# Prologue rescheduling: new order of the projection, remainder, spread, turn, value and key visits, with half of the query-weight bound moved to the scalar engine

A Trainium2 kernel in raw Bass, reviewed for correctness before it was run.

## The reference

~~~python
import numpy as np
import jax
import jax.numpy as jnp
def _softmax(x, axis=-1):
    return jax.nn.softmax(x, axis=axis)
def _gelu(x):
    return jax.nn.gelu(x, approximate=True)
def _silu(x):
    return jax.nn.silu(x)
def _sigmoid(x):
    return jax.nn.sigmoid(x)
def _layernorm(x, axis=-1, eps=1e-05):
    m = jnp.mean(x, axis=axis, keepdims=True)
    v = jnp.var(x, axis=axis, keepdims=True)
    return (x - m) / jnp.sqrt(v + eps)
def _scatter_add(tgt, idx, src, axis=0):
    return tgt.at[idx].add(src)
def _segment_sum(src, seg, n):
    return jax.ops.segment_sum(src, seg, n)
kernel_name = 'mk_flamingo_gated_d1_seqx_r2_0164e8'
def setup_inputs(seed: int=0):
    np.random.seed(seed)
    _w = jnp.asarray
    def _rec_inputs():
        import jax
        import jax.numpy as jnp
        _rk = jax.random.key(seed)
        x = -0.0003929 + 0.9999 * jax.random.normal(jax.random.fold_in(_rk, 1), (4, 2048, 512), jnp.float32)
        _lenS = 2048 - jax.random.randint(jax.random.fold_in(_rk, 7), (4,), 0, max(1, 2048 // 4) + 1, jnp.int32)
        _lenS2 = 77 - jax.random.randint(jax.random.fold_in(_rk, 8), (4,), 0, max(1, 77 // 4) + 1, jnp.int32)
        _ctx_768P = jax.random.normal(jax.random.fold_in(_rk, 11), (4, 16, 384), jnp.float32)
        _ctx_768c = jax.random.dirichlet(jax.random.fold_in(_rk, 511), 0.3 * jnp.ones((16,), jnp.float32), (4, 77))
        _ctx_768t = jnp.einsum('bsk,bkd->bsd', _ctx_768c, _ctx_768P)
        _ctx_768t = _ctx_768t * jax.lax.rsqrt(jnp.mean(jnp.square(_ctx_768t)) + 1e-12) * 0.953939
        ctx_768 = 2.09791e-05 + 1.00001 * (_ctx_768t + 0.3 * jax.random.normal(jax.random.fold_in(_rk, 611), (4, 77, 384), jnp.float32))
        _g = jax.random.normal(jax.random.fold_in(_rk, 9001), (2, 1), jnp.float32)
        _g = jnp.sign(_g) * jnp.maximum(jnp.abs(_g), 1.0) + (_g == 0) * 1.0
        g_xattn = _g[0]
        g_ffn = _g[1]
        return (x, ctx_768, g_xattn, g_ffn)
    x, ctx_768, g_xattn, g_ffn = _rec_inputs()
    def _L0_xattn_setup():
        import jax, jax.numpy as jnp
        import numpy as np
        HEADS = 16
        DIM_HEAD = 64
        SCALE = DIM_HEAD ** (-0.5)
        key = jax.random.key(seed)
        ks = jax.random.split(key, 7)
        B, SQ, SKV, QD, CD, ID = (4, 2048, 512, 512, 384, HEADS * DIM_HEAD)
        s = lambda d: 1.0 / np.sqrt(d)
        return {'x': jax.random.normal(ks[0], (B, SQ, QD), jnp.float32), 'context': jax.random.normal(ks[1], (B, SKV, CD), jnp.float32), 'Wq': jax.random.normal(ks[2], (QD, ID), jnp.float32) * s(QD), 'Wk': jax.random.normal(ks[3], (CD, ID), jnp.float32) * s(CD), 'Wv': jax.random.normal(ks[4], (CD, ID), jnp.float32) * s(CD), 'Wo': jax.random.normal(ks[5], (ID, QD), jnp.float32) * s(ID), 'bo': jnp.zeros((QD,), jnp.float32)}
    _L0_xattn_all = _L0_xattn_setup()
    _L0_xattn_in = {k: v for k, v in _L0_xattn_all.items() if k in ('Wq', 'Wk', 'Wv', 'Wo', 'bo')}
    del _L0_xattn_all
    def _L0_ffn_setup():
        import jax, jax.numpy as jnp
        import numpy as np
        NUM_OPS, B, T, D = (8, 8, 256, 512)
        key = jax.random.key(seed)
        k1, k2, k3, k4 = jax.random.split(key, 4)
        x = jax.random.normal(k1, (B, T, D), dtype=jnp.float32)
        W = jax.random.normal(k2, (NUM_OPS, D, D), dtype=jnp.float32) * 0.02
        b = jnp.zeros((NUM_OPS, D), dtype=jnp.float32)
        logits = 0.001 * jax.random.normal(k3, (NUM_OPS,), dtype=jnp.float32)
        u = jax.random.uniform(k4, (NUM_OPS,), dtype=jnp.float32, minval=1e-06, maxval=1.0 - 1e-06)
        return {'x': x, 'W': W, 'b': b, 'logits': logits, 'u': u}
    _L0_ffn_all = _L0_ffn_setup()
    _L0_ffn_in = {k: v for k, v in _L0_ffn_all.items() if k in ('W', 'b', 'logits', 'u')}
    del _L0_ffn_all
    return {'x': x, 'ctx_768': ctx_768, 'g_xattn': g_xattn, 'g_ffn': g_ffn, 'L0_xattn_Wq': _L0_xattn_in['Wq'], 'L0_xattn_Wk': _L0_xattn_in['Wk'], 'L0_xattn_Wv': _L0_xattn_in['Wv'], 'L0_xattn_Wo': _L0_xattn_in['Wo'], 'L0_xattn_bo': _L0_xattn_in['bo'], 'L0_ffn_W': _L0_ffn_in['W'], 'L0_ffn_b': _L0_ffn_in['b'], 'L0_ffn_logits': _L0_ffn_in['logits'], 'L0_ffn_u': _L0_ffn_in['u']}
def reference(x, ctx_768, g_xattn, g_ffn, L0_xattn_Wq, L0_xattn_Wk, L0_xattn_Wv, L0_xattn_Wo, L0_xattn_bo, L0_ffn_W, L0_ffn_b, L0_ffn_logits, L0_ffn_u):
    import jax
    import jax.numpy as jnp
    def _L0_xattn_ref(x, context, Wq, Wk, Wv, Wo, bo):
        import jax, jax.numpy as jnp
        import numpy as np
        HEADS = 16
        DIM_HEAD = 64
        SCALE = DIM_HEAD ** (-0.5)
        b, sq, _ = x.shape
        def split_heads(t):
            return t.reshape(b, -1, HEADS, DIM_HEAD).transpose(0, 2, 1, 3)
        q = split_heads(x @ Wq)
        k = split_heads(context @ Wk)
        v = split_heads(context @ Wv)
        sim = jnp.einsum('bhid,bhjd->bhij', q, k) * SCALE
        attn = jax.nn.softmax(sim, axis=-1)
        out = jnp.einsum('bhij,bhjd->bhid', attn, v)
        out = out.transpose(0, 2, 1, 3).reshape(b, sq, HEADS * DIM_HEAD)
        return out @ Wo + bo
    def _L0_ffn_ref(x, W, b, logits, u):
        import jax, jax.numpy as jnp
        import numpy as np
        NUM_OPS, B, T, D = (8, 8, 256, 512)
        gumbel = -jnp.log(-jnp.log(u))
        idx = jnp.argmax(jax.nn.log_softmax(logits) + gumbel)
        out = jnp.einsum('btd,de->bte', x, W[idx]) + b[idx]
        return out
    x = x + jnp.tanh(g_xattn[0]) * _L0_xattn_ref(_layernorm(x, axis=-1), ctx_768, L0_xattn_Wq, L0_xattn_Wk, L0_xattn_Wv, L0_xattn_Wo, L0_xattn_bo)
    x = x + jnp.tanh(g_ffn[0]) * _L0_ffn_ref(_layernorm(x, axis=-1), L0_ffn_W, L0_ffn_b, L0_ffn_logits, L0_ffn_u)
    return x
_drawn_inputs = setup_inputs
def setup_inputs(seed=0):
    import zlib
    import numpy as np
    out = dict(_drawn_inputs(seed))
    spreads = {'L0_xattn_bo': (0.0, 0.1), 'L0_ffn_b': (0.0, 0.1)}
    factors = {}
    for name, (base, spread) in spreads.items():
        noise = np.random.default_rng([zlib.crc32(name.encode()), seed]).standard_normal(out[name].shape)
        drawn = base * np.exp(spread * noise) if base else spread * noise
        out[name] = jnp.asarray(drawn.astype(out[name].dtype))
    for name, factor in factors.items():
        out[name] = (out[name] * factor).astype(out[name].dtype)
    return out
~~~

## The kernel before

This version passed the check below.

Parts that the change does not touch are left out, as marked.

~~~python
from contextlib import ExitStack
import concourse.bass as bass
from concourse import mybir
ALU = mybir.AluOpType
ACT = mybir.ActivationFunctionType
AX = mybir.AxisListType
F32 = mybir.dt.float32
F16 = mybir.dt.float16
U32 = mybir.dt.uint32
P = 128
HEADS = 16
DH = 64
EPS = 1e-5
FOLD_BITS = 7
XN_BITS = 8
PROB_BITS = 14
WF_BITS = 12
FLOOR = 1e-15
def flamingo_layer(nc, x, ctx_in, g_xattn, g_ffn, wq, wk, wv, wo, bo, ffn_w, ffn_b, logits, u, out):
    B, SQ, D = x.shape
    _, J, CD = ctx_in.shape
    ID = HEADS * DH
    HJ = HEADS * J
    NOPS = ffn_w.shape[0]
    KT = D // P
    CT = CD // P
    HP = ID // P
    BJ = B * J
    JS = J - 1
    HS = HEADS * JS
    BS = B * JS
    NQ = SQ // P
    NC = -(-HJ // P)
    PW = 2 * J
    CORE = DH
    REST = J - CORE
    MAIN = HEADS * CORE // P
    BODY = (NC - 1) * P
    TAIL = HJ - BODY
    TH = TAIL // 2
    LOW = NC * P
    KEYS = 2 * NC * P
    SIDE = 4 * P
    FOURS = HP // 2
    assert BODY == (MAIN + 1) * P and TAIL % 2 == 0 and TAIL + TH <= P
    HB = 512 // J
    BANKS = [(h, min(h + HB, HEADS)) for h in range(0, HEADS, HB)]
    NT = B * NQ
    RING = 2 * B
    FIRST = 6
    LOOPS = (NT - 2 - FIRST) // RING
    HD = D // 2
    PAIRS = NT // 2 - 1
    PRODUCTS = 7
    assert B == 4 and D == 512 and len(BANKS) == 3 and (NT - 2 - FIRST) % RING == 0
    with ExitStack() as stack:
        def sb(name, shape, dt=F32):
            return stack.enter_context(nc.sbuf_tensor(name, shape, dt))
        def sem(name):
            return stack.enter_context(nc.semaphore(name))
# ... lines 61 to 66 left out
        A_WORDS = B * HJ
# ... lines 68 to 84 left out
        MAIN_WORDS = B * 2 * MAIN * D // 2
# ... lines 86 to 130 left out
        kT = c.take(HP * BS).rearrange("p (h n) -> p h n", h=HP)
        wqT = c.take(HP * D).rearrange("p (h n) -> p h n", h=HP)
        k_stage = [c.take(2 * BS).rearrange("p (e n) -> p e n", e=2),
                   at(D + HP * BJ, 2 * BS).rearrange("p (e n) -> p e n", e=2)]
        assert c.at <= x2T_at and D + HP * BJ + 2 * BS <= RING * D
        free = x2T_at + KT * D
        v_stage = [at(start, 2 * D).rearrange("p (e n) -> p e n", e=2) for start in (x2T_at, free)]
        side_stage = [at(start, B * HEADS * REST).rearrange("p (b n) -> p b n", b=B) for start in (x2T_at + 2 * D, free)]
        assert free + 2 * D <= 16592 - D and 2 * D + B * HEADS * REST <= KT * D
        pick_area = sb("pick_area", [P, 88])
        pick, pick_idx = pick_area[0:1, 0:80], pick_area[0:1, 80:88].bitcast(U32)
        cst = sb("cst", [P, 32])
        stats = sb("stats", [P, 64])
        red = sb("red", [P, 64])
        VV, WO, KK, WQ, WF = range(5)
        FROM = [0, 6, 11, 16, 19]
        PARTS = [5, 4, 4, 2, 1]
        amax, top, pow2, rcp = red[:, 24:29], red[:, 29:34], red[:, 34:39], red[:, 39:44]
        scale_v, scale_q, scale_f, back_o = red[:, 44:45], red[:, 45:46], red[:, 46:47], red[:, 47:48]
        def part_of(m, n):
            return red[:, FROM[m] + n:FROM[m] + n + 1]
        def parts_of(m):
            return red[:, FROM[m]:FROM[m] + PARTS[m] + 1]
        exp_scale, o_scale, f_scale = cst[:, 0:1], cst[:, 1:2], cst[:, 2:3]
        gates, gate_in = cst[:, 4:6], cst[:, 6:8]
        neg_half, eps, neg_one = cst[:, 8:9], cst[:, 9:10], cst[:, 13:14]
        nexp_scale, rcp_bo, bo_scale = cst[:, 10:11], cst[:, 11:12], cst[:, 12:13]
        rsum = cst[:, 16:32]
        bn1, mv1, rstd1, ve1, nm1, nmean1 = stats[:, 0:6], stats[:, 6:8], stats[:, 8:9], stats[:, 9:10], stats[:, 10:11], stats[:, 11:12]
        bn2, mv2, rstd2, ve2 = stats[:, 12:18], stats[:, 18:20], stats[:, 20:21], stats[:, 21:22]
        mx, sums = stats[:, 24:40], stats[:, 40:56]
        nmx = red[:, 48:64]
        banks = stack.enter_context(nc.psum_tensor("banks", [P, 8, 512], F32))
        S_BANKS = 4
# ... lines 165 to 231 left out
        GROUPS = 4
# ... lines 233 to 240 left out
        def operand(i):
            g, j = ((0, 0), (0, 1), (2, 0), (1, 0), (3, 0), (1, 1), (2, 1))[i]
            return group_place(g)[:, :, j]
        def lone_bank(n, half):
            return banks[:, 2 * (n - 2 * PAIRS) + half, 0:HD]
        AS_LOADED, AS_SUMMED = (0, 1, 6), (4, 3, 2, 5)
# ... lines 247 to 250 left out
        PIECES = [(0, 2), (2, 3)]
        EARLY = BANKS[1][1] * CORE // P
# ... lines 253 to 265 left out
        def steps(eng, step):
            for n in range(FIRST):
                step(0, n)
            with eng.Fori(0, LOOPS) as o:
                for n in range(RING):
                    step(*tile(o, FIRST, n))
            for n in range(FIRST + LOOPS * RING, NT + 2):
                step(*tile(0, 0, n))
        UNITS = KT * HP
        VALUES = B * FOURS
        ROUND = [0, 4, 6, 2]
        STAGED_VALUES = [3, 6, 9, 12, 14]
        STAGED_KEYS = [3, 7, 11, 15, 19, 23, 30]
        V_GROUPS = [(0, 2), (2, 4), (4, 6), (6, 7), (7, 8)]
        PROJECT, REMAINDER, VALUE, SPREAD, TURN, KEY, PASS = range(7)
        VISITS = [(PROJECT, 0), (PROJECT, 1), (PROJECT, 2), (REMAINDER, 0), (VALUE, 0), (PROJECT, 3), (REMAINDER, 1), (VALUE, 1),
                  (SPREAD, 0), (TURN, 0), (REMAINDER, 2), (VALUE, 2), (REMAINDER, 3), (KEY, 0), (KEY, 1), (VALUE, 3), (TURN, 1),
                  (PASS, 0), (KEY, 2), (KEY, 3), (VALUE, 4), (PASS, 1), (KEY, 4), (KEY, 5), (VALUE, 5), (TURN, 2), (KEY, 6), (KEY, 7), (VALUE, 6),
                  (KEY, 8), (KEY, 9), (VALUE, 7), (TURN, 3), (KEY, 10), (KEY, 11), (VALUE, 8), (KEY, 12), (KEY, 13), (VALUE, 9),
                  (KEY, 14), (KEY, 15)]
        for n in range(10, VALUES):
            VISITS += [(VALUE, n)] + [(KEY, v) for v in (16 + (n - 10) * 8 // 6, 17 + (n - 10) * 8 // 6) if v < 16 + (n - 9) * 8 // 6]
        VISITS += [(KEY, v) for v in range(UNITS - HP, UNITS)]
        assert [n for kind, n in VISITS if kind == KEY] == list(range(UNITS))
        assert sorted(ROUND[VISITS.index((KEY, v)) % len(ROUND)] for v in (UNITS - HP, UNITS - HP + 1)) == [0, 2]
        def place_of(kind, n=0):
            return VISITS.index((kind, n))
        def pair_of(kind, n=0):
            return ROUND[place_of(kind, n) % len(ROUND)]
        def visited_last(place):
            last = place - len(ROUND)
            return visited_last(last) if last >= 0 and VISITS[last][0] == PASS else last
        LAST_FOLDED = (1, 2, 3, 0)
# ... lines 299 to 337 left out
        def _(sp):
            for n in range(2):
                half = slice(n * B // 2, (n + 1) * B // 2)
                sp.dma_start(ctx_raw[:, half, :], ctx_in[half, :, :].rearrange("b j n -> j b n")).then_inc(ctx_loaded[n], 16)
            for k in range(CT):
                sp.dma_start(wv_raw[:, k, :], wv[k * P:(k + 1) * P, :]).then_inc(wv_loaded[k], 16)
            sp.dma_start(pick[0:1, 0:NOPS], logits.rearrange("(a n) -> a n", a=1)).then_inc(small_loaded, 16)
            sp.dma_start(pick[0:1, 8:8 + NOPS], u.rearrange("(a n) -> a n", a=1)).then_inc(small_loaded, 16)
            for n, gate in enumerate((g_xattn, g_ffn)):
                sp.dma_start(gate_in[:, n:n + 1], gate.rearrange("(a n) -> a n", a=1).to_broadcast([P, 1])).then_inc(gates_loaded, 16)
            sp.dma_start(room_b, bo.rearrange("(a n) -> a n", a=1).to_broadcast([P, D])).then_inc(bo_loaded, 16)
            for n in range(4):
                rows = slice(n * HP // 4, (n + 1) * HP // 4)
# ... lines 351 to 355 left out
            op = sp.value_load(pick_idx[0:1, 0:1], min_val=0, max_val=NOPS - 1)
            sp.dma_start(wf_raw, ffn_w[bass.ds(op, 1), :, :].rearrange("o (k p) n -> p (o k) n", p=P)).then_inc(wf_loaded, 16)
            for n in range(2):
                rows = slice(n * KT // 2, (n + 1) * KT // 2)
                sp.dma_start(wq_raw[:, rows, :], wq.rearrange("(k p) n -> p k n", p=P)[:, rows, :]).then_inc(wq_loaded[n], 16)
            sp.dma_start(xr[:, 0, :], x[0, 0:P, :]).then_inc(x_loaded[0], 16)
            def due(semaphore, count):
# ... lines 363 to 381 left out
            for t in range(KT):
                sp.wait_ge(side_lo, 4 * (t + 1))
                sp.dma_start_transpose(vw_side[:, t].rearrange("p b c n -> p (b c) n"),
                                       sides[:, t].rearrange("p b n -> p (b n)")).then_inc(side_turned, 16)
            sp.wait_ge(bo_ready, 3)
            sp.wait_ge(side_turned, 16 * KT)
            for b in range(B):
                for s in range(2):
                    sp.dma_start(vw_side[TAIL + TH:TAIL + TH + 1, :, b, 2 * s + 1, :],
                                 bo_split[0:1, s, :].rearrange("p (t n) -> p t n", t=KT)).then_inc(bo_set, 16)
            sp.wait_ge(v_folded, 4 * VALUES)
            sp.dma_start(xr[:, 1, :], x[1, 0:P, :]).then_inc(x_loaded[1], 16)
# ... lines 394 to 493 left out
        def _(pool):
# ... lines 495 to 527 left out
            def value_split(n):
# ... lines 529 to 532 left out
                pool.wait_ge(v_stage_hi, m + 1)
                nc.gpsimd.tensor_tensor(value_chunks(n, 1), value, value_chunks(n, 0), ALU.subtract).then_inc(v_stage_lo, 1)
            def key_split(v):
                k, h = key_unit(v)
# ... lines 537 to 540 left out
                pool.wait_ge(k_stage_hi, n + 1)
                nc.gpsimd.tensor_tensor(pair_of_heads(k, 1, h), value, pair_of_heads(k, 0, h), ALU.subtract).then_inc(k_stage_lo, 1)
            for kind, n in VISITS:
                if kind == REMAINDER:
# ... lines 545 to 558 left out
            def weights_summed():
# ... lines 560 to 562 left out
                pool.wait_ge(p_lo, 4)
                nc.gpsimd.tensor_tensor(t1, b12, b11, ALU.subtract).then_inc(wf_summed, 1)
                pool.wait_ge(wf_summed, 1)
                nc.gpsimd.tensor_tensor(b12, b22, b12, ALU.subtract).then_inc(wf_summed, 1)
                pool.wait_ge(s_done, 2 * len(BANKS))
                nc.gpsimd.tensor_tensor(t2, b22, t1, ALU.subtract).then_inc(wf_summed, 1)
                pool.wait_ge(wf_summed, 3)
                pool.wait_ge(x_lo, 2)
                nc.gpsimd.tensor_tensor(t4, b21, t2, ALU.subtract).then_inc(wf_summed, 1)
            def step(o, m):
                on, mn = tile(o, m, 2)
# ... lines 574 to 581 left out
                if valid(o2) and m % 2 == 1 and paired(o2, m2):
                    pair = nth_pair(o2, m2, GROUPS)
                    left, right = slice(0, HD), slice(HD, D)
                    if positive(o2, m2, 2):
                        pool.wait_ge(x2_lo, pair)
                    nc.gpsimd.tensor_tensor(room_c, room_b[:, left], room_b[:, right], ALU.add).then_inc(x2_summed, 1)
                    pool.wait_ge(x2_summed, pair + 1)
                    nc.gpsimd.tensor_tensor(room_b[:, left], room_a[:, left], room_b[:, left], ALU.subtract).then_inc(x2_summed, 1)
                    pool.wait_ge(x2_summed, pair + 2)
                    pool.wait_ge(x2_lo, pair + 1)
                    nc.gpsimd.tensor_tensor(room_a[:, left], room_c, room_a[:, left], ALU.subtract).then_inc(x2_summed, 1)
                    pool.wait_ge(x2_summed, pair + 3)
                    nc.gpsimd.tensor_tensor(room_a[:, right], room_a[:, right], room_a[:, left], ALU.subtract).then_inc(x2_summed, 1)
                if valid(o2):
                    if is_tile(o2, m2, 0):
# ... lines 597 to 606 left out
        def _(act):
# ... lines 608 to 612 left out
            act.wait_ge(pick_step, 2)
            nc.scalar.activation(pick[0:1, 24:32], pick[0:1, 16:24], ACT.Exp, accum_out=pick[0:1, 32:33]).then_inc(pick_step, 1)
            act.wait_ge(pick_step, 3)
            nc.scalar.activation(pick[0:1, 33:34], pick[0:1, 32:33], ACT.Ln).then_inc(pick_step, 1)
# ... lines 617 to 624 left out
                    act.wait_ge(xT_turned, nth(o1, m1, 16))
                    act.wait_ge(p_lo, nth(o1, m1, 4) - 4)
                nc.scalar.activation(xn_place(o1, m1), xr[:, m1, :], ACT.Identity, bias=nm1, scale=rstd1).then_inc(xn_ready, 1)
            def x_high(o1, m1):
                act.wait_ge(xn_ready, nth(o1, m1) + 1)
                if positive(o1, m1, 1):
                    act.wait_ge(xT_turned, nth(o1, m1, 16))
                nc.scalar.activation(xs[:, 0, :], xn_place(o1, m1), ACT.Copy, scale=2.0 ** XN_BITS).then_inc(x_hi, 1)
            for h0, h1 in V_GROUPS:
                act.wait_ge(v_done, h1)
                nc.scalar.copy(vT[:, h0:h1, :], banks[:, h0:h1, 0:BJ]).then_inc(v_copied, 1)
            def copy_k(n):
                act.wait_ge(k_done, 2 * n + 2)
                nc.scalar.copy(kT[:, 2 * n:2 * n + 2, :],
                               banks[:, pair_of(PROJECT, n):pair_of(PROJECT, n) + 2, 0:BS]).then_inc(k_copied, 1)
            copy_k(0)
            act.wait_ge(scale_v_ready, 1)
            act.wait_ge(v_copied, len(V_GROUPS))
            nc.scalar.activation(vT[:, 5:HP, :], vT[:, 5:HP, :], ACT.Copy, scale=scale_v).then_inc(v_scaled_end, 1)
            def side_copied(t):
                act.wait_ge(side_done, 2 * (t + 1))
                if t == 0:
                    act.wait_ge(parts_ready[WF], 1)
                if t >= 2:
                    act.wait_ge(side_lo, 4 * (t - 1))
                for e in range(2):
                    place = side_stage[t % 2].rearrange("p b (i e m) -> p b i e m", i=FOURS, e=2)[:, :, :, e, :]
                    value = banks[:, pair_of(REMAINDER, t) + e, 0:B * HP * REST].rearrange("p (b i m) -> p b i m", b=B, i=FOURS)
                    nc.scalar.copy(place, value).then_inc(side_staged, 1)
            def value_high(n):
                first = pair_of(VALUE, n)
                act.wait_ge(v_folded, 4 * (n + 1))
                if n >= VALUES - FOURS:
                    act.wait_ge(side_turned, 16 * KT)
                if staged(n):
                    m = staged_before(n)
                    if m == 1:
                        act.wait_ge(side_lo, 4 * KT)
                    if m >= 2:
                        act.wait_ge(v_stage_lo, m - 1)
# ... lines 665 to 669 left out
                first = pair_of(KEY, v)
                act.wait_ge(a_done, 2 * (v + 1))
                if key_staged(v):
                    n = key_staged_before(v)
                    if n >= 2:
                        act.wait_ge(k_stage_lo, n - 1)
                    nc.scalar.copy(k_stage[n % 2], banks[:, first:first + 2, 0:BS]).then_inc(k_staged, 1)
                else:
                    nc.scalar.copy(pair_of_heads(k, 0, h), pair_banks(first)).then_inc(a_hi, 1)
            def copy_q(n):
                first = pair_of(TURN, n)
                act.wait_ge(wqT_done, 2 * n + 2)
                act.wait_ge(scale_q_ready, 1)
                nc.scalar.activation(wqT[:, 2 * n:2 * n + 2, :], banks[:, first:first + 2, :], ACT.Copy, scale=scale_q).then_inc(wqT_copied[n % 2], 1)
            for kind, n in VISITS:
                if kind == PROJECT and n > 0:
                    copy_k(n)
                if kind == REMAINDER:
                    side_copied(n)
                if kind == VALUE:
                    value_high(n)
                if kind == KEY:
                    key_high(n)
                if kind == TURN and n % 2 == 1:
                    copy_q(n)
                if (kind, n) == (VALUE, 2):
                    x_normalized(0, 0)
                if (kind, n) == (REMAINDER, 3):
                    x_high(0, 0)
            act.wait_ge(exp_scale_ready, 2)
            def exponentials(o, m, k):
                h0, h1 = BANKS[k]
                act.wait_ge(nmx_ready, nth(o, m, len(BANKS)) + k + 1)
# ... lines 703 to 705 left out
                for h in range(h0, h1):
                    place = place_of_head(h)
                    nc.scalar.activation(probs_of(place, place + 1), s_heads(m, k)[:, h - h0, :], ACT.Exp,
                                         bias=nmx[:, h:h + 1], scale=exp_scale, accum_out=sums[:, place:place + 1]).then_inc(exp_done, 1)
            def probs_high(o, m, n):
                h0, h1 = heads_of(PIECES[n])
# ... lines 712 to 751 left out
            def weights_high(places):
# ... lines 753 to 756 left out
                for i in places:
                    if i == 4:
                        act.wait_ge(wf_summed, 4)
                    part = (b11, b21, t2, b12, t1, t4, b22)[i]
                    nc.scalar.activation(wf_split[:, i, 0], part, ACT.Copy, scale=scale_f).then_inc(wf_hi, 1)
            def step(o, m):
                o1, m1 = tile(o, m, 1)
# ... lines 764 to 800 left out
        def _(dve):
# ... lines 802 to 804 left out
            dve.wait_ge(pick_step, 1)
            nc.vector.tensor_scalar(shifted_logits, draw_logits, pick[0:1, 34:35], None, ALU.subtract).then_inc(pick_step, 1)
            dve.wait_ge(pick_step, 6)
            nc.vector.tensor_scalar(pick[0:1, 56:64], shifted_logits, pick[0:1, 33:34], None, ALU.subtract).then_inc(pick_step, 1)
            dve.wait_ge(pick_step, 7)
            nc.vector.tensor_tensor(pick[0:1, 64:72], pick[0:1, 56:64], pick[0:1, 48:56], ALU.subtract).then_inc(pick_step, 1)
            dve.wait_ge(pick_step, 8)
            nc.vector.max(pick[0:1, 72:80], pick[0:1, 64:72]).then_inc(pick_step, 1)
            dve.wait_ge(pick_step, 9)
            nc.vector.max_index(pick_idx[0:1, :], pick[0:1, 72:80], pick[0:1, 64:72]).then_inc(idx_ready, 1)
            def part(m, n, data):
                return nc.vector.tensor_reduce(part_of(m, n), data, AX.XY, ALU.max, apply_absolute_value=True).then_inc(parts_ready[m], 1)
            def largest(m):
                dve.wait_ge(parts_ready[m], PARTS[m])
                nc.vector.reduce_max(amax[:, m:m + 1], parts_of(m), AX.X).then_inc(amax_ready[m], 1)
            def power_of_two(m, bank, at=0):
# ... lines 821 to 835 left out
            def value_part(n):
                dve.wait_ge(v_copied, n + 1)
                part(VV, n, vT[:, V_GROUPS[n][0]:V_GROUPS[n][1], :])
            def key_part(n):
                dve.wait_ge(k_copied, n + 1)
                part(KK, n, kT[:, 2 * n:2 * n + 2, :])
            dve.wait_ge(floor_set, 1)
            for n in range(4):
                dve.wait_ge(wo_loaded[n], 16)
                part(WO, n, wo_raw[:, n * HP // 4:(n + 1) * HP // 4, :])
            largest(WO)
            dve.wait_ge(bo_loaded, 16)
            nc.vector.tensor_reduce(bo_scale, room_b, AX.X, ALU.max, apply_absolute_value=True).then_inc(bo_parts, 1)
            dve.wait_ge(bo_parts, 1)
            nc.vector.tensor_scalar(bo_scale, bo_scale, FLOOR, None, ALU.max).then_inc(bo_parts, 1)
            dve.wait_ge(bo_parts, 2)
            nc.vector.tensor_scalar(bo_scale.bitcast(U32), bo_scale.bitcast(U32), 0x7F800000, None, ALU.bitwise_and).then_inc(bo_parts, 1)
            dve.wait_ge(bo_parts, 3)
            nc.vector.reciprocal(rcp_bo, bo_scale).then_inc(bo_parts, 1)
            value_part(0)
            value_part(1)
            value_part(2)
            power_of_two(WO, 2)
            value_part(3)
            value_part(4)
            largest(VV)
            power_of_two(VV, 3)
            dve.wait_ge(pow_step[WO], 3)
            dve.wait_ge(pow_step[VV], 3)
            nc.vector.scalar_tensor_tensor(out=scale_v, in0=rcp[:, VV:VV + 1], scalar=2.0 ** FOLD_BITS, in1=rcp[:, WO:WO + 1],
                                           op0=ALU.mult, op1=ALU.mult).then_inc(bo_parts, 1)
            dve.wait_ge(bo_parts, 5)
            nc.vector.tensor_scalar(rcp_bo, rcp_bo, 2.0 ** PROB_BITS, scale_v, ALU.mult, ALU.min).then_inc(bo_parts, 1)
            dve.wait_ge(bo_parts, 6)
            nc.vector.tensor_copy(scale_v, rcp_bo).then_inc(scale_v_ready, 1)
            dve.wait_ge(scale_v_ready, 1)
            for h0, h1 in ((0, 1), (1, 2), (2, 5)):
                nc.vector.tensor_scalar(vT[:, h0:h1, :], vT[:, h0:h1, :], scale_v, None, ALU.mult).then_inc(v_scaled, 1)
            def value_low(n):
                if staged(n):
                    return
                first = pair_of(VALUE, n)
                dve.wait_ge(vw_hi, highs_after(n))
                nc.vector.tensor_tensor(value_chunks(n, 1), banks[:, first:first + 2, :], value_chunks(n, 0), ALU.subtract).then_inc(vw_lo, 1)
            def key_low(v):
                if key_staged(v):
# ... lines 882 to 887 left out
                nc.vector.tensor_tensor(pair_of_heads(k, 1, h), pair_banks(pair_of(KEY, v)), pair_of_heads(k, 0, h),
                                        ALU.subtract).then_inc(a_lo, 1)
            def copy_q(n):
                first = pair_of(TURN, n)
                dve.wait_ge(wqT_done, 2 * n + 2)
                dve.wait_ge(scale_q_ready, 1)
                nc.vector.tensor_scalar(wqT[:, 2 * n:2 * n + 2, :], banks[:, first:first + 2, :], scale_q, None, ALU.mult).then_inc(wqT_copied[0], 1)
            def scales():
                back = 2.0 ** -FOLD_BITS
                nc.vector.tensor_scalar(scale_f, rcp[:, WF:WF + 1], 2.0 ** WF_BITS, None, ALU.mult).then_inc(scale_f_ready, 1)
                nc.vector.scalar_tensor_tensor(out=exp_scale, in0=pow2[:, KK:KK + 1], scalar=back * 2.0 ** -XN_BITS * DH ** -0.5,
                                               in1=pow2[:, WQ:WQ + 1], op0=ALU.mult, op1=ALU.mult).then_inc(exp_scale_ready, 1)
                nc.vector.reciprocal(back_o, scale_v).then_inc(o_scale_ready, 1)
                dve.wait_ge(gate_ready, 1)
                nc.vector.scalar_tensor_tensor(out=f_scale, in0=pow2[:, WF:WF + 1], scalar=2.0 ** (-WF_BITS - XN_BITS),
                                               in1=gates[:, 1:2], op0=ALU.mult, op1=ALU.mult).then_inc(f_scale_ready, 1)
                dve.wait_ge(exp_scale_ready, 1)
                nc.vector.tensor_scalar(nexp_scale, exp_scale, -1.0, None, ALU.mult).then_inc(exp_scale_ready, 1)
                dve.wait_ge(o_scale_ready, 1)
                nc.vector.scalar_tensor_tensor(out=o_scale, in0=back_o, scalar=2.0 ** -PROB_BITS, in1=gates[:, 0:1],
                                               op0=ALU.mult, op1=ALU.mult).then_inc(o_scale_ready, 1)
            dve.wait_ge(wf_loaded, 16)
            part(WF, 0, wf_raw)
            largest(WF)
            key_part(0)
            key_part(1)
            nc.vector.tensor_scalar(room_b, room_b, scale_v, None, ALU.mult).then_inc(bo_ready, 1)
            dve.wait_ge(bo_ready, 1)
            nc.vector.tensor_copy(bo_split[0:1, 0, :], room_b[0:1, :]).then_inc(bo_ready, 1)
            dve.wait_ge(bo_ready, 2)
            nc.vector.tensor_tensor(bo_split[0:1, 1, :], room_b[0:1, :], bo_split[0:1, 0, :], ALU.subtract).then_inc(bo_ready, 1)
            for kind, n in VISITS:
                if kind == VALUE:
                    value_low(n)
                if kind == KEY:
                    key_low(n)
                if kind == TURN and n % 2 == 0:
                    copy_q(n)
                if kind == PROJECT and n >= 2:
                    key_part(n)
                if (kind, n) == (PROJECT, 2):
                    for half in range(2):
                        dve.wait_ge(wq_loaded[half], 16)
                        part(WQ, half, wq_raw[:, half * KT // 2:(half + 1) * KT // 2, :])
                    largest(WQ)
                if (kind, n) == (PROJECT, 3):
                    largest(KK)
                if kind == SPREAD:
                    first = pair_of(SPREAD)
                    power_of_two(KK, first)
                    power_of_two(WQ, first + 1)
                    dve.wait_ge(pow_step[KK], 3)
                    dve.wait_ge(pow_step[WQ], 3)
                    nc.vector.scalar_tensor_tensor(out=scale_q, in0=rcp[:, KK:KK + 1], scalar=2.0 ** FOLD_BITS, in1=rcp[:, WQ:WQ + 1],
                                                   op0=ALU.mult, op1=ALU.mult).then_inc(scale_q_ready, 1)
                    power_of_two(WF, first, P)
                if (kind, n) == (PROJECT, 3):
                    x_moments(0, 0)
                    dve.wait_ge(x_stats, 1)
                    x_variance()
                if (kind, n) == (KEY, 1):
                    x_low(0, 0)
                if (kind, n) == (KEY, 12):
                    scales()
                if (kind, n) == (KEY, 24):
                    x_moments(0, 1)
                if (kind, n) == (KEY, 25):
                    dve.wait_ge(x_stats, 2)
                    x_variance()
            NB = len(BANKS)
            def maxima(o, m, k):
                h0, h1 = BANKS[k]
                dve.wait_ge(s_done, nth(o, m, NB) + k + 1)
                nc.vector.reduce_max(mx[:, h0:h1], s_heads(m, k), AX.X).then_inc(mx_ready, 1)
                dve.wait_ge(mx_ready, nth(o, m, NB) + k + 1)
                nc.vector.tensor_scalar(nmx[:, h0:h1], mx[:, h0:h1], nexp_scale, None, ALU.mult).then_inc(nmx_ready, 1)
            def softmax(o, m, n):
                h0, h1 = heads_of(PIECES[n])
# ... lines 966 to 968 left out
                dve.wait_ge(rsum_ready, nth(o, m, 2) + n + 1)
                nc.vector.tensor_tensor(values, values, factors.unsqueeze(2).to_broadcast([P, h1 - h0, J]), ALU.mult).then_inc(p_ready, 1)
            def probs_low(o, m, n):
                h0, h1 = heads_of(PIECES[n])
# ... lines 973 to 979 left out
            def attention_sum(o, m):
# ... lines 981 to 983 left out
                nc.vector.scalar_tensor_tensor(out=xr[:, m, :], in0=o_ps, scalar=o_scale, in1=xr[:, m, :],
                                               op0=ALU.mult, op1=ALU.add).then_inc(x2_ready, 1)
                dve.wait_ge(x2_ready, nth(o, m) + 1)
                nc.vector.bn_stats(bn2, xr[:, m, :]).then_inc(x2_stats, 1)
            def x2_variance(o, m):
                nc.vector.bn_aggr(mv2, bn2).then_inc(x2_var, 1)
            def x2_normalized(o, m):
# ... lines 991 to 993 left out
                elif positive(o, m, 2):
                    dve.wait_ge(x2_lo, nth_pair(o, m, GROUPS) - (1 if m % 2 == 0 else 2))
                nc.vector.tensor_scalar(room_b if m % 2 else room_a, xr[:, m, :], mv2[:, 0:1], rstd2, ALU.subtract, ALU.mult).then_inc(x2n_ready, 1)
            def group_low(g, value, last=False):
                stage = group_stage(g, last)
# ... lines 999 to 1006 left out
            def corner_low():
                dve.wait_ge(corner_hi, 1)
                nc.vector.scalar_tensor_tensor(out=corner_split[:, 1], in0=corner_raw, scalar=scale_f, in1=corner_split[:, 0],
                                               op0=ALU.mult, op1=ALU.subtract).then_inc(corner_lo, 1)
            def added(o, m, i):
                part = (chain, side_sum, chain, cross, chain, cross, chain)[i]
# ... lines 1013 to 1024 left out
                if i == 4:
                    dve.wait_ge(f_added, nth_pair(o, m, PRODUCTS) + i)
                nc.vector.scalar_tensor_tensor(out=half, in0=part, scalar=f_scale, in1=half, op0=ALU.mult, op1=ALU.add).then_inc(f_added, 1)
            def lone_output(n, half):
                o, m = tile(0, 0, n)
                cols = slice(half * HD, (half + 1) * HD)
                dve.wait_ge(f_lone, 2 * (n - 2 * PAIRS) + half + 1)
                dve.wait_ge(x2b_ready, n + 1)
                nc.vector.scalar_tensor_tensor(out=xr[:, m, cols], in0=lone_bank(n, half), scalar=f_scale, in1=xr[:, m, cols],
                                               op0=ALU.mult, op1=ALU.add).then_inc(out_ready, 1)
            def weights_low(places, highs):
                (b11, b12), (b21, b22) = wf_quarter
                t1, t2, t4 = wf_sum
                for n, i in enumerate(places):
                    part = (b11, b21, t2, b12, t1, t4, b22)[i]
                    dve.wait_ge(wf_hi, highs + n + 1)
                    nc.vector.scalar_tensor_tensor(out=wf_split[:, i, 1], in0=part, scalar=scale_f, in1=wf_split[:, i, 0],
                                                   op0=ALU.mult, op1=ALU.subtract).then_inc(wf_lo, 1)
            def last_steps():
                pair, left, last = tile(0, 0, NT - 4), tile(0, 0, NT - 2), tile(0, 0, NT - 1)
# ... lines 1045 to 1131 left out
        def _(pe):
# ... lines 1133 to 1136 left out
            def spread(m, bank, at=0):
                pe.wait_ge(amax_ready[m], 1)
                nc.tensor.transpose(banks[:, bank, at:at + P], amax[:, m:m + 1].to_broadcast([P, P]), ident).then_inc(amax_spread[m], 1)
            def keep_running(count, bank=HP - 1):
                for _ in range(count):
                    nc.tensor.transpose(banks[:, bank, 0:P], ident, ident)
            def keep_warm(count, bank=HP - 1):
                folded = a_split[0][:, 0, 0, :]
                for _ in range(count):
# ... lines 1146 to 1155 left out
            for k in range(CT):
                pe.wait_ge(wv_loaded[k], 16)
                for h in range(HP):
                    mm = nc.tensor.matmul(banks[:, h, 0:BJ], wv_raw[:, k, h * P:(h + 1) * P], ctxT[:, k, :],
                                          start=k == 0, stop=k == CT - 1)
                    if k == CT - 1:
                        mm.then_inc(v_done, 1)
            def keys_of(h):
                if h == 0:
                    pe.wait_ge(ctxT_shifted, B)
                if h % (HP // 2) == 0:
                    pe.wait_ge(wk_loaded[h // (HP // 2)], 16)
                for k in range(CT):
                    mm = nc.tensor.matmul(banks[:, pair_of(PROJECT, h // 2) + h % 2, 0:BS], wk_raw[:, k, h * P:(h + 1) * P], ctxT_from_last[:, k, :],
                                          start=k == 0, stop=k == CT - 1)
                mm.then_inc(k_done, 1)
            def query_turned(n):
                if n == 0:
                    for half in range(2):
                        pe.wait_ge(wq_loaded[half], 16)
                for h in (2 * n, 2 * n + 1):
                    for k in range(KT):
# ... lines 1178 to 1226 left out
                k, h = key_unit(v)
                for e in range(2):
                    rows = slice(DH * e, DH * e + DH)
                    nc.tensor.matmul(banks[:, pair_of(KEY, v) + e, 0:BS], wqT[rows, h, k * P:(k + 1) * P], kT[rows, h, :],
                                     start=True, stop=True).then_inc(a_done, 1)
            for place, (kind, n) in enumerate(VISITS):
                if kind == PASS:
                    continue
                if kind == PROJECT and n == 0:
                    pe.wait_ge(v_copied, 2)
                    spread(WO, 2)
                taken_before(place)
                if kind == PROJECT:
                    keys_of(2 * n)
                    keys_of(2 * n + 1)
                if (kind, n) == (PROJECT, 0):
                    spread(VV, 3)
                if (kind, n) == (REMAINDER, 0):
                    pe.wait_ge(v_scaled, 3)
                    pe.wait_ge(v_scaled_end, 1)
                if kind == REMAINDER:
                    remainder(n)
                if kind == VALUE:
                    value_unit(n)
                if kind == SPREAD:
                    spread(WF, pair_of(SPREAD), P)
                    spread(KK, pair_of(SPREAD))
                    spread(WQ, pair_of(SPREAD) + 1)
                if kind == TURN:
                    query_turned(n)
                if kind == KEY and n < 2 * HP and n % 4 == 0:
# ... lines 1258 to 1260 left out
            def bank_folded(n):
                taken = max(v for v in range(UNITS) if pair_of(KEY, v) == n // 2 * 2)
                pe.wait_ge(a_lo, key_highs_after(max(taken, UNITS - HP - 1)))
                pe.wait_ge(k_stage_lo, key_staged_before(UNITS - HP))
                pe.wait_ge(k_staged, key_staged_before(taken + 1))
            def heads_folded(n):
# ... lines 1267 to 1292 left out
            def attention(o, m):
# ... lines 1294 to 1301 left out
                else:
                    all_folded()
                    pe.wait_ge(vw_lo, highs_after(VALUES - 1))
                    pe.wait_ge(v_stage_lo, len(STAGED_VALUES))
                    pe.wait_ge(side_turned, 16 * KT)
                    pe.wait_ge(bo_set, 16 * 2 * B)
                def values_of(s, ch):
# ... lines 1309 to 1409 left out
_INS = ["x", "ctx_768", "g_xattn", "g_ffn", "L0_xattn_Wq", "L0_xattn_Wk", "L0_xattn_Wv", "L0_xattn_Wo", "L0_xattn_bo",
        "L0_ffn_W", "L0_ffn_b", "L0_ffn_logits", "L0_ffn_u"]
def kernel(**inputs):
# ... lines 1413 to 1418 left out
    for name in _INS:
        a = np.ascontiguousarray(inputs[name])
        arrays[f"in_{name}"] = a
        args.append(nc.dram_tensor(f"in_{name}", a.shape, mb.dt.from_np(a.dtype), kind="ExternalInput").ap())
    shape = inputs["x"].shape
    args.append(nc.dram_tensor("out_0", shape, mb.dt.float32, kind="ExternalOutput").ap())
# ... lines 1425 to 1428 left out
~~~

## The change

The change shortens the prologue. It runs all four key projections first, so the key and query scales, the first query turn and the first key units start earlier. The bound on half of Wq moves from the vector engine to ScalarE, as sums of absolute values. An upper bound serves, because only a power of two is taken from it. The Wf maximum, the bias split and the first tile's statistics move to places where the vector engine would otherwise wait.

~~~diff
--- before.py
+++ after.py
@@ -142,10 +142,10 @@
         cst = sb("cst", [P, 32])
         stats = sb("stats", [P, 64])
         red = sb("red", [P, 64])
         VV, WO, KK, WQ, WF = range(5)
-        FROM = [0, 6, 11, 16, 19]
-        PARTS = [5, 4, 4, 2, 1]
+        FROM = [0, 6, 11, 16, 20]
+        PARTS = [5, 4, 4, 3, 1]
         amax, top, pow2, rcp = red[:, 24:29], red[:, 29:34], red[:, 34:39], red[:, 39:44]
         scale_v, scale_q, scale_f, back_o = red[:, 44:45], red[:, 45:46], red[:, 46:47], red[:, 47:48]
         def part_of(m, n):
             return red[:, FROM[m] + n:FROM[m] + n + 1]
@@ -277,10 +277,10 @@
         STAGED_VALUES = [3, 6, 9, 12, 14]
         STAGED_KEYS = [3, 7, 11, 15, 19, 23, 30]
         V_GROUPS = [(0, 2), (2, 4), (4, 6), (6, 7), (7, 8)]
         PROJECT, REMAINDER, VALUE, SPREAD, TURN, KEY, PASS = range(7)
-        VISITS = [(PROJECT, 0), (PROJECT, 1), (PROJECT, 2), (REMAINDER, 0), (VALUE, 0), (PROJECT, 3), (REMAINDER, 1), (VALUE, 1),
-                  (SPREAD, 0), (TURN, 0), (REMAINDER, 2), (VALUE, 2), (REMAINDER, 3), (KEY, 0), (KEY, 1), (VALUE, 3), (TURN, 1),
+        VISITS = [(PROJECT, 0), (PROJECT, 1), (PROJECT, 2), (PROJECT, 3), (REMAINDER, 0), (SPREAD, 0), (TURN, 0), (VALUE, 0),
+                  (REMAINDER, 1), (KEY, 0), (KEY, 1), (VALUE, 1), (REMAINDER, 2), (TURN, 1), (VALUE, 2), (REMAINDER, 3), (VALUE, 3),
                   (PASS, 0), (KEY, 2), (KEY, 3), (VALUE, 4), (PASS, 1), (KEY, 4), (KEY, 5), (VALUE, 5), (TURN, 2), (KEY, 6), (KEY, 7), (VALUE, 6),
                   (KEY, 8), (KEY, 9), (VALUE, 7), (TURN, 3), (KEY, 10), (KEY, 11), (VALUE, 8), (KEY, 12), (KEY, 13), (VALUE, 9),
                   (KEY, 14), (KEY, 15)]
         for n in range(10, VALUES):
@@ -636,9 +636,16 @@
             def copy_k(n):
                 act.wait_ge(k_done, 2 * n + 2)
                 nc.scalar.copy(kT[:, 2 * n:2 * n + 2, :],
                                banks[:, pair_of(PROJECT, n):pair_of(PROJECT, n) + 2, 0:BS]).then_inc(k_copied, 1)
+            def query_bounds():
+                act.wait_ge(floor_set, 1)
+                act.wait_ge(wq_loaded[0], 16)
+                act.wait_ge(v_done, HP)
+                for k in range(KT // 2):
+                    nc.scalar.activation(wv_raw[:, 0, :], wq_raw[:, k, :], ACT.Abs, accum_out=part_of(WQ, 1 + k)).then_inc(parts_ready[WQ], 1)
             copy_k(0)
+            copy_k(1)
             act.wait_ge(scale_v_ready, 1)
             act.wait_ge(v_copied, len(V_GROUPS))
             nc.scalar.activation(vT[:, 5:HP, :], vT[:, 5:HP, :], ACT.Copy, scale=scale_v).then_inc(v_scaled_end, 1)
             def side_copied(t):
@@ -681,10 +688,12 @@
                 act.wait_ge(wqT_done, 2 * n + 2)
                 act.wait_ge(scale_q_ready, 1)
                 nc.scalar.activation(wqT[:, 2 * n:2 * n + 2, :], banks[:, first:first + 2, :], ACT.Copy, scale=scale_q).then_inc(wqT_copied[n % 2], 1)
             for kind, n in VISITS:
-                if kind == PROJECT and n > 0:
+                if kind == PROJECT and n > 1:
                     copy_k(n)
+                if (kind, n) == (PROJECT, 2):
+                    query_bounds()
                 if kind == REMAINDER:
                     side_copied(n)
                 if kind == VALUE:
                     value_high(n)
@@ -858,8 +867,12 @@
             power_of_two(WO, 2)
             value_part(3)
             value_part(4)
             largest(VV)
+            dve.wait_ge(wf_loaded, 16)
+            part(WF, 0, wf_raw)
+            largest(WF)
+            key_part(0)
             power_of_two(VV, 3)
             dve.wait_ge(pow_step[WO], 3)
             dve.wait_ge(pow_step[VV], 3)
             nc.vector.scalar_tensor_tensor(out=scale_v, in0=rcp[:, VV:VV + 1], scalar=2.0 ** FOLD_BITS, in1=rcp[:, WO:WO + 1],
@@ -905,18 +918,15 @@
                 nc.vector.tensor_scalar(nexp_scale, exp_scale, -1.0, None, ALU.mult).then_inc(exp_scale_ready, 1)
                 dve.wait_ge(o_scale_ready, 1)
                 nc.vector.scalar_tensor_tensor(out=o_scale, in0=back_o, scalar=2.0 ** -PROB_BITS, in1=gates[:, 0:1],
                                                op0=ALU.mult, op1=ALU.mult).then_inc(o_scale_ready, 1)
-            dve.wait_ge(wf_loaded, 16)
-            part(WF, 0, wf_raw)
-            largest(WF)
-            key_part(0)
             key_part(1)
-            nc.vector.tensor_scalar(room_b, room_b, scale_v, None, ALU.mult).then_inc(bo_ready, 1)
-            dve.wait_ge(bo_ready, 1)
-            nc.vector.tensor_copy(bo_split[0:1, 0, :], room_b[0:1, :]).then_inc(bo_ready, 1)
-            dve.wait_ge(bo_ready, 2)
-            nc.vector.tensor_tensor(bo_split[0:1, 1, :], room_b[0:1, :], bo_split[0:1, 0, :], ALU.subtract).then_inc(bo_ready, 1)
+            def bias_split():
+                nc.vector.tensor_scalar(room_b, room_b, scale_v, None, ALU.mult).then_inc(bo_ready, 1)
+                dve.wait_ge(bo_ready, 1)
+                nc.vector.tensor_copy(bo_split[0:1, 0, :], room_b[0:1, :]).then_inc(bo_ready, 1)
+                dve.wait_ge(bo_ready, 2)
+                nc.vector.tensor_tensor(bo_split[0:1, 1, :], room_b[0:1, :], bo_split[0:1, 0, :], ALU.subtract).then_inc(bo_ready, 1)
             for kind, n in VISITS:
                 if kind == VALUE:
                     value_low(n)
                 if kind == KEY:
@@ -925,11 +935,10 @@
                     copy_q(n)
                 if kind == PROJECT and n >= 2:
                     key_part(n)
                 if (kind, n) == (PROJECT, 2):
-                    for half in range(2):
-                        dve.wait_ge(wq_loaded[half], 16)
-                        part(WQ, half, wq_raw[:, half * KT // 2:(half + 1) * KT // 2, :])
+                    dve.wait_ge(wq_loaded[1], 16)
+                    part(WQ, 0, wq_raw[:, KT // 2:KT, :])
                     largest(WQ)
                 if (kind, n) == (PROJECT, 3):
                     largest(KK)
                 if kind == SPREAD:
@@ -940,13 +949,14 @@
                     dve.wait_ge(pow_step[WQ], 3)
                     nc.vector.scalar_tensor_tensor(out=scale_q, in0=rcp[:, KK:KK + 1], scalar=2.0 ** FOLD_BITS, in1=rcp[:, WQ:WQ + 1],
                                                    op0=ALU.mult, op1=ALU.mult).then_inc(scale_q_ready, 1)
                     power_of_two(WF, first, P)
-                if (kind, n) == (PROJECT, 3):
+                if (kind, n) == (VALUE, 0):
+                    bias_split()
                     x_moments(0, 0)
                     dve.wait_ge(x_stats, 1)
                     x_variance()
-                if (kind, n) == (KEY, 1):
+                if (kind, n) == (VALUE, 3):
                     x_low(0, 0)
                 if (kind, n) == (KEY, 12):
                     scales()
                 if (kind, n) == (KEY, 24):
@@ -1238,9 +1248,9 @@
                 taken_before(place)
                 if kind == PROJECT:
                     keys_of(2 * n)
                     keys_of(2 * n + 1)
-                if (kind, n) == (PROJECT, 0):
+                if (kind, n) == (PROJECT, 1):
                     spread(VV, 3)
                 if (kind, n) == (REMAINDER, 0):
                     pe.wait_ge(v_scaled, 3)
                     pe.wait_ge(v_scaled_end, 1)
~~~

## The check

The check is the build for the chip, then a run in the instruction-level simulator with its race detector on. The run must end, and the outputs must be finite and agree with the reference within bounds. The ways it can end:

A. it passes
B. a data race: two accesses to the same memory (SBUF, PSUM or DRAM) that nothing orders, a PSUM bank conflict among them
C. a semaphore race: a wait that different increments can meet, or an increment or clear that is not ordered with a wait and can change what the wait sees
D. deadlock or hang: instructions wait on each other for ever, whether the build finds the cycle, the simulator stops, or the run times out
E. NaN or inf turns up in an output or on the way
F. wrong values: finite, but they differ from the reference by more than the check allows
G. a read of memory that was never written or still holds another tile's data, or an access out of bounds
H. the build refuses the kernel: no space, an operand or instruction that the hardware rules do not allow, or a check of the builder such as low-precision accumulation
I. the chip stops the program with an error

## The review, before the run

**Part slots.** `FROM = [0, 6, 11, 16, 20]` with `PARTS = [5, 4, 4, 3, 1]` puts WQ in columns 16–18 with its floor at 19. WF takes 20 with its floor at 21, and `amax` starts at 24, so nothing overlaps. ScalarE writes columns 17 and 18, and VectorE writes 16. The new `act.wait_ge(floor_set, 1)` orders the fill before the accumulator writes. The fill itself is not shown; it must reach column 21.

**Counts.** `parts_ready[WQ]` receives one VectorE and two ScalarE increments. `largest(WQ)` waits for 3, the whole total, so no subset of increments can satisfy it.

**Numerics.** A row sum of |Wq| is about 1024·0.044·0.8 ≈ 36, so the power of two becomes 32 instead of 0.125, and A shrinks by 2^8. A goes from about 128 to about 0.5. The fp16 low half then has steps of 2^-24, still near 2^-24 relative to A. `scale_q` and `exp_scale` use the same power, so the scaling cancels. Overflow only becomes less likely.

**Visit order.** Both prefixes hold 17 entries, so every later place keeps its bank pair. With `ROUND = [0, 4, 6, 2]` the new pairs are P0→0, P1→4, P2→6, P3→2, R0→0, S0→4, T0→6, V0→2, R1→0, K0→4, K1→6, V1→2, R2→0, T1→4, V2→6, R3→2, V3→0. Each reuse has a computable predecessor. T2 at place 25 skips both PASS entries and lands on T1.

**Deadlock.**
- ScalarE now needs `k_done` 4 before `scale_v_ready`. P1 needs loads, V copies, Pool's `ctxT_shifted` and `amax_ready[WO]`, and none of them waits for `scale_v_ready`.
- VectorE waits for `wf_loaded` and `k_copied` 1 before `power_of_two(VV, 3)`. P0 and `copy_k(0)` precede these.
- PE reaches `spread(VV, 3)` after P1, and `largest(VV)` does not depend on it.
- `query_bounds` precedes `copy_k(3)`, R0 and S0, and waits only for loads, the fill and V.
- `x_low` moves to V3, after `x_high` at R3. K1 now comes before R3, so this move is required.
- Pool's remainder and staged work keep their relative order.

**Scratch `wv_raw[:, 0, :]`.** `act.wait_ge(v_done, HP)` covers the V matmuls that read it. If value or key output later shares this memory, those writes come after S0. S0 needs `amax_ready[WQ]`, hence both activations. Two risks remain:
- The two activations write the same scratch with no wait between them. This is write after write on one in-order engine and nothing reads the result. The kernel's `keep_running` already repeats writes on PE, though that is no proof for ScalarE.
- A Pool fill of aliased memory, ordered only after `v_done`, would conflict. None is visible.

**Least trusted place: P3 in banks 2 and 3.** `spread(WO, 2)` and `spread(VV, 3)` leave data there for VectorE. The old occupant of place 3 was R0, which waits for `v_scaled` 3 and so for both reads. P3 has no such line; its only protection is `taken_before(3)`, whose body is not shown. If that waits only for `v_copied`, P3's start matmul races with `power_of_two(VV, 3)`. VectorE reaches that read later than before, after the WF and first key parts. The visit table is built to be permuted and `taken_before` is general, so a wait on `pow_step` for this pair is plausible. The shown code does not prove it.

**Bias.** `bias_split` at V0 still gives `bo_ready` 3 increments, and SP needs them only after the side transposes. Between the two positions, no shown code touches `room_b`.

The schedule, counts and scaling close. What stays open is one hidden guard and the rule for same-engine scratch writes.

A 51, B 35, C 3, D 4, E 1, F 3, G 2, H 1, I 0.

Forecast: A

## The result

The version failed with a data race.

~~~text
RaceCondition: Single-core race (core 0)
WRITE(fold_area) without proper synchronization with prior op WRITE(fold_area) which is Activation instruction #19, but this WRITE is only synchronized with Activation instructions through #15.
Prior Instruction I-1242 : ACT Activation wait:S[v_done]>=8 out=[dt.float32@fold_area_set+4928:[[19712, 128], [1, 1024]], dt.float32@red_set+17:[[64, 128], [1, 1]]] in=[dt.float32@fold_area_set+14784:[[19712, 128], [1, 1024]], 0, 1, 0] func=ActivationFunctionType.Abs  update:S[parts_ready3]++1
Current Instruction I-1243 : ACT Activation out=[dt.float32@fold_area_set+4928:[[19712, 128], [1, 1024]], dt.float32@red_set+18:[[64, 128], [1, 1]]] in=[dt.float32@fold_area_set+15808:[[19712, 128], [1, 1024]], 0, 1, 0] func=ActivationFunctionType.Abs  update:S[parts_ready3]++1
~~~

## The repair

A later version passed the same check. Against the failing version:

~~~diff
--- before.py
+++ after.py
@@ -636,19 +636,19 @@
             def copy_k(n):
                 act.wait_ge(k_done, 2 * n + 2)
                 nc.scalar.copy(kT[:, 2 * n:2 * n + 2, :],
                                banks[:, pair_of(PROJECT, n):pair_of(PROJECT, n) + 2, 0:BS]).then_inc(k_copied, 1)
             def query_bounds():
                 act.wait_ge(floor_set, 1)
                 act.wait_ge(wq_loaded[0], 16)
                 act.wait_ge(v_done, HP)
                 for k in range(KT // 2):
-                    nc.scalar.activation(wv_raw[:, 0, :], wq_raw[:, k, :], ACT.Abs, accum_out=part_of(WQ, 1 + k)).then_inc(parts_ready[WQ], 1)
+                    nc.scalar.activation(wv_raw[:, k, :], wq_raw[:, k, :], ACT.Abs, accum_out=part_of(WQ, 1 + k)).then_inc(parts_ready[WQ], 1)
             copy_k(0)
             copy_k(1)
             act.wait_ge(scale_v_ready, 1)
             act.wait_ge(v_copied, len(V_GROUPS))
             nc.scalar.activation(vT[:, 5:HP, :], vT[:, 5:HP, :], ACT.Copy, scale=scale_v).then_inc(v_scaled_end, 1)
             def side_copied(t):
                 act.wait_ge(side_done, 2 * (t + 1))
                 if t == 0:
                     act.wait_ge(parts_ready[WF], 1)
~~~

## Why

The fault is in `query_bounds`. Its loop is `for k in range(KT // 2):`. With D = 512 and P = 128, `KT` is 4, so the loop makes two trips. Each trip issues `nc.scalar.activation(wv_raw[:, 0, :], wq_raw[:, k, :], ACT.Abs, accum_out=part_of(WQ, 1 + k))`. The input and the accumulator column move with `k`, but the full-size output stays at row 0.

The message shows exactly this. I-1242 and I-1243 read `fold_area_set+14784` and `+15808`, which are 1024 words apart: rows 0 and 1 of `wq_raw`. Their accumulators go to `red_set+17` and `+18`, which are columns FROM[WQ] + 1 and + 2 of `red`. Both write `fold_area_set+4928` over 128 rows of 1024 words. These bytes are a discarded by-product, because only the accumulator sums are wanted.

The three waits of `query_bounds` stand before the loop, and I-1243 carries no wait. The increments on `parts_ready[WQ]` are waited for by VectorE in `largest(WQ)`, and no ScalarE wait on them is shown. So ScalarE issues the second write with nothing that says the first has completed. The checker does not accept program order on ScalarE as that proof.

The numbers in the message fit this. If every `nc.scalar` call counts as one Activation instruction, the two bounds are #19 and #20. Before them come `copy_k(2)` as #18, the scaling of `vT` as #17, `copy_k(1)` as #16 and `copy_k(0)` as #15. ScalarE knows that `copy_k(0)` is complete because it waited for `scale_v_ready`, which VectorE raises only after `key_part(0)` has waited for `k_copied`. That gives "only synchronized with Activation instructions through #15". The tool does not print this list, so the count is an inference.

The repair changes one index, `wv_raw[:, 0, :]` to `wv_raw[:, k, :]`. With the rows of `wv_raw` 1024 words apart, as its 1024-column contents imply (its definition is not shown), the second output moves to word 4928 + 1024 = 5952, where the first output ends, so the two writes share no byte. The row exists: CD = 384 gives `CT` = 3, and `k` reaches 1. It is also free. `act.wait_ge(v_done, HP)` waits for the eight increments of the final `k == CT - 1` trip, after every V matmul has read every row of `wv_raw`.

This removes the conflict; it does not hide it from the checker. The two activations still run back to back without a wait between them, and they no longer need one.

The repaired version differs from the failing one only in this line and passes. The new visit order, the moved Wf and bias work, the count of three on `parts_ready[WQ]` and the early `PROJECT, 3` in banks 2 and 3 therefore were not the fault, and they hold under this check.

A wait between the two activations would also order them (not run). It should not use `parts_ready[WQ]` at 1, because VectorE's `part(WQ, 0, ...)` increments the same semaphore and could satisfy that wait.

## On a chip

Probably no harm to the result: no shown line reads the overwritten row afterwards, the two sums go to different columns, and VectorE waits for all three parts before it uses them. The Trainium skill's PSUM page calls the ScalarE queue strict FIFO, but no page measures whether two unsynchronised ScalarE writes land in order, so harmlessness rests on the unread output in the code and was not run on a chip.

## The review in hindsight

The review found the place, listed it as a remaining risk, and still forecast a pass. Its step reads: "This is write after write on one in-order engine and nothing reads the result." It left the rule for such writes open and leaned on queue order and on an unread output. Neither was established as enough for the race check, and the review said itself that `keep_running` on PE "is no proof for ScalarE".

The code pointed the other way. ScalarE waits on its own work elsewhere: `act.wait_ge(pick_step, 3)` directly follows ScalarE's own increment, and `x_high` waits on `xn_ready`, which ScalarE raises. Those are reads after writes, but they show that the kernel does not rely on ScalarE's queue order there. Other shown ScalarE loops also give each trip its own output: `probs_of(place, place + 1)`, `wf_split[:, i, 0]`, and the `e` halves in `side_copied`. In the ScalarE code shown, only `query_bounds` repeats an output with no wait between.

The review does not say how its 35 for B divides, but it named P3 in banks 2 and 3, not this spot, as least trusted. The repaired version leaves that order alone and passes, so that doubt was not the fault. The counts, bank pairs and deadlock tracing stood up.

## What to carry to other kernels

When an instruction is used only for its accumulator, its full-size output is still a write and the race checker tracks it. In a loop on an engine other than PE, give each trip its own scratch region or put a wait or an explicit drain between trips, even on one engine and even if nothing reads the scratch. In a change that adds such a loop, compare which index moves in the input, the output and the accumulator. Before waiting on an engine's own increment, check that no other engine's increment of the same semaphore can meet that wait in its place.
